# Squaring schedule with a period of three over all 64 remaining units, and the Rayleigh quotient moved from the attention loop into the tail

A Trainium2 kernel in raw Bass, reviewed for correctness before it was run.

## The reference

~~~python
import numpy as np
import jax
import jax.numpy as jnp
def _softmax(x, axis=-1):
    return jax.nn.softmax(x, axis=axis)
def _gelu(x):
    return jax.nn.gelu(x, approximate=True)
def _silu(x):
    return jax.nn.silu(x)
def _sigmoid(x):
    return jax.nn.sigmoid(x)
def _layernorm(x, axis=-1, eps=1e-05):
    m = jnp.mean(x, axis=axis, keepdims=True)
    v = jnp.var(x, axis=axis, keepdims=True)
    return (x - m) / jnp.sqrt(v + eps)
def _scatter_add(tgt, idx, src, axis=0):
    return tgt.at[idx].add(src)
def _segment_sum(src, seg, n):
    return jax.ops.segment_sum(src, seg, n)
kernel_name = 'mk_perceiver_d1_seqx_r8_a4fb94'
def setup_inputs(seed: int=0):
    np.random.seed(seed)
    _w = jnp.asarray
    def _rec_inputs():
        import jax
        import jax.numpy as jnp
        _rk = jax.random.key(seed)
        x = -0.0002928 + 1 * jax.random.normal(jax.random.fold_in(_rk, 1), (4, 128, 128), jnp.float32)
        _lenS = 128 - jax.random.randint(jax.random.fold_in(_rk, 7), (4,), 0, max(1, 128 // 4) + 1, jnp.int32)
        _lenS2 = 2048 - jax.random.randint(jax.random.fold_in(_rk, 8), (4,), 0, max(1, 2048 // 4) + 1, jnp.int32)
        _ctx_1024P = jax.random.normal(jax.random.fold_in(_rk, 11), (4, 16, 128), jnp.float32)
        _ctx_1024c = jax.random.dirichlet(jax.random.fold_in(_rk, 511), 0.3 * jnp.ones((16,), jnp.float32), (4, 2048))
        _ctx_1024t = jnp.einsum('bsk,bkd->bsd', _ctx_1024c, _ctx_1024P)
        _ctx_1024t = _ctx_1024t * jax.lax.rsqrt(jnp.mean(jnp.square(_ctx_1024t)) + 1e-12) * 0.953939
        ctx_1024 = -1.39393e-06 + 0.999914 * (_ctx_1024t + 0.3 * jax.random.normal(jax.random.fold_in(_rk, 611), (4, 2048, 128), jnp.float32))
        _validS = jnp.arange(128)[None, :] < _lenS[:, None]
        _validS2 = jnp.arange(2048)[None, :] < _lenS2[:, None]
        _causal = jnp.tril(jnp.ones((128, 128), dtype=bool))
        mask_1x1xSxS2_ff0 = jnp.where(jnp.ones((1, 1, 128, 2048), dtype=bool), 0.0, -1000000000.0).astype(jnp.float32)
        return (x, ctx_1024, mask_1x1xSxS2_ff0)
    x, ctx_1024, mask_1x1xSxS2_ff0 = _rec_inputs()
    def _L0_xattn_setup():
        import jax, jax.numpy as jnp
        import numpy as np
        D_MODEL = 128
        N_HEADS = 16
        HEAD_DIM = D_MODEL // N_HEADS
        key = jax.random.key(seed)
        ks = jax.random.split(key, 12)
        B, S = (2, 256)
        s = 1.0 / np.sqrt(D_MODEL)
        return {'Q': jax.random.normal(ks[0], (B, S, D_MODEL), jnp.float32), 'K': jax.random.normal(ks[1], (B, S, D_MODEL), jnp.float32), 'V': jax.random.normal(ks[2], (B, S, D_MODEL), jnp.float32), 'mask': jnp.zeros((1, 1, S, S), jnp.float32), 'Wq': jax.random.normal(ks[3], (D_MODEL, D_MODEL), jnp.float32) * s, 'bq': jnp.zeros((D_MODEL,), jnp.float32), 'Wk': jax.random.normal(ks[4], (D_MODEL, D_MODEL), jnp.float32) * s, 'bk': jnp.zeros((D_MODEL,), jnp.float32), 'Wv': jax.random.normal(ks[5], (D_MODEL, D_MODEL), jnp.float32) * s, 'bv': jnp.zeros((D_MODEL,), jnp.float32), 'Wo': jax.random.normal(ks[6], (D_MODEL, D_MODEL), jnp.float32) * s, 'bo': jnp.zeros((D_MODEL,), jnp.float32)}
    _L0_xattn_all = _L0_xattn_setup()
    _L0_xattn_in = {k: v for k, v in _L0_xattn_all.items() if k in ('Wq', 'bq', 'Wk', 'bk', 'Wv', 'bv', 'Wo', 'bo')}
    del _L0_xattn_all
    def _L0_attn_setup():
        import jax, jax.numpy as jnp
        import numpy as np
        import math
        EPS_A = 0.0001
        EPS = 1e-12
        def _l2_bounded(W, bound=1.0):
            sigma = jnp.linalg.svd(W, compute_uv=False)[0]
            return W / jnp.maximum(sigma / bound, 1.0)
        B, T, D = (4, 512, 128)
        N, D_out = (128, 128)
        key = jax.random.key(seed)
        ks = jax.random.split(key, 4)
        u = jax.random.normal(ks[0], (B, T, D), jnp.float32)
        W_in = 0.02 * jax.random.normal(ks[1], (N, D), jnp.float32)
        W_out = 0.02 * jax.random.normal(ks[2], (D_out, N), jnp.float32)
        Wp = 0.02 * jax.random.normal(ks[3], (3 * N, D), jnp.float32)
        bp = jnp.zeros((3 * N,), jnp.float32)
        rho, delta0 = (0.99, 1.0)
        alpha0 = -math.log(rho) / delta0
        alpha_log = jnp.full((N,), math.log(math.expm1(alpha0)), jnp.float32)
        delta_bias = jnp.full((N,), math.log(math.expm1(delta0)), jnp.float32)
        log_gamma = jnp.array(0.0, jnp.float32)
        return dict(u=u, W_in=W_in, W_out=W_out, Wp=Wp, bp=bp, alpha_log=alpha_log, delta_bias=delta_bias, log_gamma=log_gamma)
    _L0_attn_all = _L0_attn_setup()
    _L0_attn_in = {k: v for k, v in _L0_attn_all.items() if k in ('W_in', 'W_out', 'Wp', 'bp', 'alpha_log', 'delta_bias', 'log_gamma')}
    del _L0_attn_all
    def _L0_ffn_setup():
        import jax, jax.numpy as jnp
        import numpy as np
        def _binarize(w):
            alpha = jax.lax.stop_gradient(jnp.mean(jnp.abs(w), axis=1, keepdims=True))
            bw = alpha * jnp.sign(w)
            return w + jax.lax.stop_gradient(bw - w)
        key = jax.random.key(seed)
        k1, k2, k3, k4, k5 = jax.random.split(key, 5)
        D, H = (128, 512)
        x = jax.random.normal(k1, (64, 196, D), dtype=jnp.float32)
        w1 = jax.random.normal(k2, (H, D), dtype=jnp.float32) * 0.02
        b1 = jax.random.normal(k3, (H,), dtype=jnp.float32) * 0.02
        w2 = jax.random.normal(k4, (D, H), dtype=jnp.float32) * 0.02
        b2 = jax.random.normal(k5, (D,), dtype=jnp.float32) * 0.02
        return {'x': x, 'w1': w1, 'b1': b1, 'w2': w2, 'b2': b2}
    _L0_ffn_all = _L0_ffn_setup()
    _L0_ffn_in = {k: v for k, v in _L0_ffn_all.items() if k in ('w1', 'b1', 'w2', 'b2')}
    del _L0_ffn_all
    return {'x': x, 'ctx_1024': ctx_1024, 'mask_1x1xSxS2_ff0': mask_1x1xSxS2_ff0, 'L0_xattn_Wq': _L0_xattn_in['Wq'], 'L0_xattn_bq': _L0_xattn_in['bq'], 'L0_xattn_Wk': _L0_xattn_in['Wk'], 'L0_xattn_bk': _L0_xattn_in['bk'], 'L0_xattn_Wv': _L0_xattn_in['Wv'], 'L0_xattn_bv': _L0_xattn_in['bv'], 'L0_xattn_Wo': _L0_xattn_in['Wo'], 'L0_xattn_bo': _L0_xattn_in['bo'], 'L0_attn_W_in': _L0_attn_in['W_in'], 'L0_attn_W_out': _L0_attn_in['W_out'], 'L0_attn_Wp': _L0_attn_in['Wp'], 'L0_attn_bp': _L0_attn_in['bp'], 'L0_attn_alpha_log': _L0_attn_in['alpha_log'], 'L0_attn_delta_bias': _L0_attn_in['delta_bias'], 'L0_attn_log_gamma': _L0_attn_in['log_gamma'], 'L0_ffn_w1': _L0_ffn_in['w1'], 'L0_ffn_b1': _L0_ffn_in['b1'], 'L0_ffn_w2': _L0_ffn_in['w2'], 'L0_ffn_b2': _L0_ffn_in['b2']}
def reference(x, ctx_1024, mask_1x1xSxS2_ff0, L0_xattn_Wq, L0_xattn_bq, L0_xattn_Wk, L0_xattn_bk, L0_xattn_Wv, L0_xattn_bv, L0_xattn_Wo, L0_xattn_bo, L0_attn_W_in, L0_attn_W_out, L0_attn_Wp, L0_attn_bp, L0_attn_alpha_log, L0_attn_delta_bias, L0_attn_log_gamma, L0_ffn_w1, L0_ffn_b1, L0_ffn_w2, L0_ffn_b2):
    import jax
    import jax.numpy as jnp
    def _L0_xattn_ref(Q, K, V, mask, Wq, bq, Wk, bk, Wv, bv, Wo, bo):
        import jax, jax.numpy as jnp
        import numpy as np
        D_MODEL = 128
        N_HEADS = 16
        HEAD_DIM = D_MODEL // N_HEADS
        B, Sq, _ = Q.shape
        Sk = K.shape[1]
        q = (Q @ Wq.T + bq).reshape(B, Sq, N_HEADS, HEAD_DIM).transpose(0, 2, 1, 3)
        k = (K @ Wk.T + bk).reshape(B, Sk, N_HEADS, HEAD_DIM).transpose(0, 2, 1, 3)
        v = (V @ Wv.T + bv).reshape(B, Sk, N_HEADS, HEAD_DIM).transpose(0, 2, 1, 3)
        scores = jnp.einsum('bhqd,bhkd->bhqk', q, k) / jnp.sqrt(jnp.asarray(HEAD_DIM, q.dtype))
        scores = scores + mask
        attn = jax.nn.softmax(scores, axis=-1)
        out = jnp.einsum('bhqk,bhkd->bhqd', attn, v)
        out = out.transpose(0, 2, 1, 3).reshape(B, Sq, D_MODEL)
        return out @ Wo.T + bo
    def _L0_attn_ref(u, W_in, W_out, Wp, bp, alpha_log, delta_bias, log_gamma):
        import jax, jax.numpy as jnp
        import numpy as np
        import math
        EPS_A = 0.0001
        EPS = 1e-12
        def _l2_bounded(W, bound=1.0):
            sigma = jnp.linalg.svd(W, compute_uv=False)[0]
            return W / jnp.maximum(sigma / bound, 1.0)
        Win_n = _l2_bounded(W_in)
        Wout_n = _l2_bounded(W_out)
        u_scaled = jnp.exp(log_gamma) * jnp.einsum('btd,nd->btn', u, Win_n)
        raw = jnp.einsum('btd,kd->btk', u, Wp) + bp
        delta_raw, b_raw, c_raw = jnp.split(raw, 3, axis=-1)
        delta = jax.nn.softplus(delta_raw + delta_bias)
        alpha = jax.nn.softplus(alpha_log)
        a = jnp.minimum(jnp.exp(-delta * alpha), 1.0 - EPS_A)
        b = jnp.tanh(b_raw)
        c = jnp.tanh(c_raw)
        p = a * a + c * c
        r = b * b
        q = a * b
        disc = (p - r) * (p - r) + 4.0 * q * q
        lam_max = 0.5 * (p + r + jnp.sqrt(disc + EPS))
        sigma = jnp.sqrt(lam_max + EPS)
        scale = jnp.maximum(sigma, 1.0)
        a = a / scale
        b = b / scale
        c = c / scale
        bu = b * u_scaled
        def combine(left, right):
            a1, b1 = left
            a2, b2 = right
            return (a2 * a1, a2 * b1 + b2)
        a_p, b_p = jax.lax.associative_scan(combine, (a, bu), axis=1)
        z_bt = jnp.concatenate([jnp.zeros_like(b_p[:, :1]), b_p[:, :-1]], axis=1)
        y_hat = c * z_bt
        y = jnp.einsum('btn,on->bto', y_hat, Wout_n)
        return y
    def _L0_ffn_ref(x, w1, b1, w2, b2):
        import jax, jax.numpy as jnp
        import numpy as np
        def _binarize(w):
            alpha = jax.lax.stop_gradient(jnp.mean(jnp.abs(w), axis=1, keepdims=True))
            bw = alpha * jnp.sign(w)
            return w + jax.lax.stop_gradient(bw - w)
        bw1 = _binarize(w1)
        h = jnp.einsum('bsd,hd->bsh', x, bw1) + b1
        h = jax.nn.gelu(h, approximate=False)
        bw2 = _binarize(w2)
        out = jnp.einsum('bsh,dh->bsd', h, bw2) + b2
        return out
    x = x + _L0_xattn_ref(_layernorm(x, axis=-1), ctx_1024, ctx_1024, mask_1x1xSxS2_ff0, L0_xattn_Wq, L0_xattn_bq, L0_xattn_Wk, L0_xattn_bk, L0_xattn_Wv, L0_xattn_bv, L0_xattn_Wo, L0_xattn_bo)
    x = x + _L0_attn_ref(_layernorm(x, axis=-1), L0_attn_W_in, L0_attn_W_out, L0_attn_Wp, L0_attn_bp, L0_attn_alpha_log, L0_attn_delta_bias, L0_attn_log_gamma)
    x = x + _L0_ffn_ref(_layernorm(x, axis=-1), L0_ffn_w1, L0_ffn_b1, L0_ffn_w2, L0_ffn_b2)
    return x
_drawn_inputs = setup_inputs
def setup_inputs(seed=0):
    import zlib
    import numpy as np
    out = dict(_drawn_inputs(seed))
    spreads = {'L0_xattn_bq': (0.0, 0.376),
     'L0_xattn_bk': (0.0, 0.8),
     'L0_xattn_bv': (0.0, 0.1),
     'L0_xattn_bo': (0.0, 0.1),
     'L0_attn_bp': (0.0, 0.8),
     'L0_attn_alpha_log': (-4.595119953155518, 0.6),
     'L0_attn_delta_bias': (0.5413248538970947, 0.6)}
    factors = {'L0_attn_W_in': 5.559,
     'L0_attn_W_out': 5.318,
     'L0_attn_Wp': 5.494,
     'L0_ffn_b1': 8.0,
     'L0_ffn_b2': 3.169}
    for name, (base, spread) in spreads.items():
        noise = np.random.default_rng([zlib.crc32(name.encode()), seed]).standard_normal(out[name].shape)
        drawn = base * np.exp(spread * noise) if base else spread * noise
        out[name] = jnp.asarray(drawn.astype(out[name].dtype))
    for name, factor in factors.items():
        out[name] = (out[name] * factor).astype(out[name].dtype)
    return out
~~~

## The kernel before

This version passed the check below.

Parts that the change does not touch are left out, as marked.

~~~python
import concourse.bass as bass
from concourse import mybir
from contextlib import ExitStack
import math
F32 = mybir.dt.float32
BF16 = mybir.dt.bfloat16
I32 = mybir.dt.int32
ALU = mybir.AluOpType
ACT = mybir.ActivationFunctionType
AX = mybir.AxisListType
P = 128
HEAD_COLS = 9
SQUARINGS = 24
SQ_PERIOD = 4
TINY = 1e-36
LN_EPS = 1e-5
EPS = 1e-12
EPS_A = 1e-4
TWO_ONES = 1.0019378662109375
def perceiver_block(nc, x, ctx_in, mask, Wq, bq, Wk, bk, Wv, bv, Wo, bo, W_in, W_out, Wp, bp,
                    alpha_log, delta_bias, log_gamma, w1, b1, w2, b2, ident_in, gather_in, head_rows_in, out):
    B, T, D = x.shape
    KEYS = ctx_in.shape[1]
    HEADS = 16
    HD = D // HEADS
    PAIRS = HEADS // 2
    CHUNKS = KEYS // 512
    KT = KEYS // P
    HID = w1.shape[0]
    HB = HID // P
    TOK = B * T
    UNITS = B * PAIRS * CHUNKS
    ALL_PAIRS = B * PAIRS
    ALL_CHUNKS = B * CHUNKS
    EARLY = CHUNKS
    FIRST = 2 * CHUNKS
    CTX_SLOTS = 6
    LEAD = 8
    WARM_UP = 7
    WARM_LN2, WARM_Y, WARM_Y0, WARM_LN3 = 8, 16, 6, 8
    SQUARE_UNITS = 64
    RAY_UNITS = SQUARE_UNITS + 2 * SQUARINGS
    assert (T, D, CHUNKS, B, HD) == (128, 128, 4, 4, 8)
    PARTS = 3
    TRIPLE = HD * PARTS
    ROWS = 2 * TRIPLE + HD
    ALL_ROWS = ROWS + PARTS
    HALF_ROWS = 64
    LOADS = 16 * 4
    BK, BQ, BV, ALPHA, DBIAS, BP0, B1_0, VECS = 0, 1, 2, 3, 4, 5, 8, 12
    ctx = ExitStack()
    with ctx:
        def sb(name, shape, dt=F32):
            return ctx.enter_context(nc.sbuf_tensor(name, shape, dt))
        sems = {}
        def sem(name):
            sems[name] = ctx.enter_context(nc.semaphore(name))
# ... lines 58 to 60 left out
        gather = sb("gather", [P, 2 * HEAD_COLS])
        ones = sb("ones", [P, P])
        x_sb = sb("x_sb", [P, B, D])
        w_kv = sb("w_kv", [P, 3, D])
# ... lines 65 to 69 left out
        W_IN, W_OUT, W_O, W_P = 0, 1, 2, 3
# ... lines 71 to 120 left out
        ps = ctx.enter_context(nc.psum_tensor("ps", [P, 8, 512], F32))
# ... lines 122 to 126 left out
        STATE = q32[:, :]
        q_dram = nc.dram_tensor("q_rows_dram", (PAIRS, 2, HALF_ROWS, TOK), BF16, kind="Internal").ap()
        k_dram = nc.dram_tensor("k_parts_dram", (B, D, PARTS, KEYS), BF16, kind="Internal").ap()
# ... lines 130 to 174 left out
        HALF = TOK // 2
        halves = (range(0, B // 2), range(B // 2, B))
        TURN, PROJ = 2, 1
        RAW_DELTA, RAW_BC, RAW_U = 3, 0, 1
        Y, HIDDEN, OUT = 3, 0, 3
# ... lines 180 to 184 left out
        def store_k(eng, n):
            b, c = divmod(n, CHUNKS)
            eng.dma_start(k_dram[b, :, :, 512 * c:512 * c + 512], k_parts[:, :, 512 * n:512 * n + 512]
                          ).then_inc(k_stored[b % 2] if b else k_first[c], 16)
        def load_half_pair(eng, i, h, keys, loaded):
            b, p = divmod(i, PAIRS)
# ... lines 191 to 214 left out
        def _(sp):
# ... lines 216 to 254 left out
            for i in range(4, ALL_PAIRS):
                if i % PAIRS == 0:
                    sp.wait_ge(k_stored[i // PAIRS % 2], 16 * CHUNKS * (2 if i // PAIRS == 3 else 1))
                load_pair(i)
                if i == 5:
# ... lines 260 to 283 left out
        def _(pe):
# ... lines 285 to 324 left out
            pe.wait_ge(once("qT_ready"), 2)
            pe.matmul(ps[:, 2, 0:P], kvT[:, 2, :], xnT[:, 0:T], start=True, stop=True).then_inc(once("q_done"), 1)
            turn_ctx(1, 3)
            pe.wait_ge(r1_ready, 1)
# ... lines 329 to 363 left out
            def scores_allowed(u):
# ... lines 365 to 371 left out
                elif c == 0:
                    if i < 4:
                        pe.wait_ge(second_heads[min(i, 2) + 1], LOADS // 2 if i == 1 else LOADS)
                    pe.wait_ge(k_rows_loaded[i % 4], LOADS * (i // 4) + (LOADS // 2 if i % 4 else 0))
                    if i == PAIRS:
                        pe.wait_ge(once("q_loaded"), 16 * 4)
# ... lines 378 to 429 left out
            def turn_max(i):
                pe.wait_ge(split_step, 4 * i + 4)
                return pe.matmul(ps[:, 7 if i else 6, 128:128 + P], max_cols[:, i % 2, :], ident_bf[:, :], start=True, stop=True)
            def side_taken(i):
                wait(pe, o_copied, i)
                wait(pe, q_max_ready, min(i + 2, ALL_PAIRS))
            def side_turns(i):
                if i > 0:
                    t = turn_out(i - 1)
# ... lines 439 to 441 left out
            def side_prep(n, at, i):
                m = n - FIRST
                if at == 0:
                    wait(pe, v_half_ready, 2 * m)
                    if n == ALL_CHUNKS - 1:
                        pe.wait_ge(pow_ready, 1)
                        pe.wait_ge(once("gram_ready"), 1)
                    turn_ctx(7, n)
# ... lines 450 to 488 left out
            def turn_binary(half):
# ... lines 490 to 492 left out
                t.then_inc(once("w_turned"), 1)
            def sum_norms(norms):
                pe.wait_ge(once("ones_ready"), 2)
                pe.wait_ge(fro_ready, 2 * norms + 2)
                pe.matmul(ps[:, 7, 0:2], ones[:, :], fro[:, :], start=True, stop=True).then_inc(fro_summed, 1)
            def square(k):
                pe.wait_ge(pow_ready, k + 1)
                for w in range(2):
                    t = pe.matmul(ps[:, 7, P * w:P * w + P], power[:, k % 2, w, :], power[:, k % 2, w, :],
                                  start=True, stop=True)
                t.then_inc(sq_done, 1)
            def side_squares(g, i):
                m, at = divmod(g - SQUARE_UNITS, 8)
                k = SQ_PERIOD * m
                if at == 0:
                    pe.wait_ge(fro_inv_ready, 2 * m + 1)
                    square(k)
                elif at == 1:
                    pe.wait_ge(pow_ready, k + 2)
                    side_turns(i)
                elif at == 2:
                    side_taken(i)
                    square(k + 1)
                elif at == 3:
                    square(k + 2)
                elif at == 4:
                    square(k + 3)
                elif at == 5:
                    pe.wait_ge(pow_ready, k + 5)
                    side_turns(i)
                elif at == 6 and m in (0, 1, 3, 4):
                    side_taken(i)
                    if m == 0:
                        pe.wait_ge(ld["w"], 32)
                        turn_weights(0, 4)
                    elif m == 1:
                        turn_vectors()
                        turn_weights(4, 2)
                    else:
                        turn_binary(m - 3)
                elif at == 7 and k + SQ_PERIOD < SQUARINGS:
                    if m < 2:
                        pe.wait_ge(once("wT_ready"), m + 1)
                    elif m > 2:
                        pe.wait_ge(once("wT_ready"), m)
                    else:
                        side_taken(i)
                    sum_norms(m + 1)
            def side_last(g, i):
                at = g - RAY_UNITS
                if at == 0:
                    side_taken(i - 1)
                    pe.wait_ge(pow_ready, SQUARINGS + 1)
                    for w in range(2):
                        t = pe.matmul(ps[:, 7, P * w:P * w + P], gram[:, w, :], power[:, 0, w, :],
                                      start=True, stop=True)
                    t.then_inc(once("ray_done"), 1)
                elif at % CHUNKS == 1:
                    if at == 1:
                        pe.wait_ge(once("ray_ready"), 4)
                    else:
                        side_taken(i - 1)
                        pe.wait_ge(once("norm_step"), 1 if at > 5 else 0)
                    side_turns(i)
                elif at == 6:
                    side_taken(i)
                    pe.matmul(ps[:, 7, 0:4], ones[:, :], ray[:, :], start=True, stop=True
                              ).then_inc(once("ray_summed"), 1)
            def early_turn(n):
                pe.wait_ge(ctxT_ready, n)
                turn_ctx(4, n)
            def early_k(n):
                pe.wait_ge(k32_ready, n - EARLY)
                project_k(5, n)
            def early_v(n):
                pe.wait_ge(v_ready, n)
                project_v(7, n)
            def attend(masked):
# ... lines 571 to 599 left out
                for g in range(UNITS):
                    i = g // CHUNKS
                    ahead = g + LEAD < UNITS
                    if ahead:
                        scores_allowed(g + LEAD)
                        half_scores(g + LEAD, 1, masked)
                    if g + 1 < UNITS:
                        keyscores(g + 1, 0, masked)
                    if ahead:
                        half_scores(g + LEAD, 0, masked).then_inc(scores_ready, 1)
                    if g + 1 < UNITS:
                        keyscores(g + 1, 1, masked)
                    pv(g)
                    if g == 0:
                        pe.wait_ge(q_max_ready, 1)
                    if g < SQUARE_UNITS:
                        side_prep(FIRST + g // 8, g % 8, i)
                    elif g < RAY_UNITS:
                        side_squares(g, i)
                    else:
                        side_last(g, i)
                side_taken(ALL_PAIRS - 1)
                turn_out(ALL_PAIRS - 1).then_inc(turned, 1)
            def turn_half(h, src, s):
                for b in halves[h]:
                    t = turn(bank(h, TURN)[:, P * (b % 2):P * (b % 2) + P], src[:, b, :])
                t.then_inc(s, 1)
            def by_token(h, at, lhsT, rhs, s):
                for b in halves[h]:
                    t = pe.matmul(bank(h, at)[:, P * (b % 2):P * (b % 2) + P], lhsT[:, P * b:P * b + P], rhs,
                                  start=True, stop=True)
                t.then_inc(s, 1)
            def finish():
                pe.wait_ge(o_ready, B)
                for h in range(2):
                    turn_half(h, o_nat, once("oN_turned"))
                for h in range(2):
                    pe.wait_ge(once("oNT_ready"), h + 1)
                    by_token(h, PROJ, xnT, wT[:, W_O, :], once("attn_done"))
                keep_busy(TURN, WARM_LN2)
                for h in range(2):
                    pe.wait_ge(once("ln_ready"), 2 * h + 2)
                    turn_half(h, xn, once("ln_turned"))
                for h in range(2):
                    pe.wait_ge(once("lnT_ready"), h + 1)
                    pe.matmul(bank(h, RAW_DELTA)[:, 0:HALF], wT[:, W_P, :], xnT[:, cols(h)], start=True, stop=True
                              ).then_inc(once("ssm_done"), 1)
                for h in range(2):
                    for i in range(2):
                        t = pe.matmul(bank(h, RAW_BC)[:, HALF * i:HALF * i + HALF], wT[:, W_P + 1 + i, :],
                                      xnT[:, cols(h)], start=True, stop=True)
                    t.then_inc(once("ssm_done"), 1)
                for h in range(2):
                    pe.matmul(bank(h, RAW_U)[:, 0:HALF], wT[:, W_IN, :], xnT[:, cols(h)], start=True, stop=True
                              ).then_inc(once("ssm_done"), 1)
                pe.wait_ge(once("scale_ready"), 1)
                keep_busy(TURN, WARM_Y)
                for h in range(2):
                    pe.wait_ge(once("yhat_ready"), h + 1)
                    by_token(h, Y, q_r1, wT[:, W_OUT, :], once("y_done"))
                    keep_busy(TURN, WARM_LN3 if h else WARM_Y0)
                for h in range(2):
                    pe.wait_ge(once("ln_ready"), B + 2 * h + 2)
                    turn_half(h, xn, once("ln_turned"))
                for h in range(2):
                    pe.wait_ge(once("lnT_ready"), 2 + h + 1)
                    for i in range(HB):
                        t = pe.matmul(bank(h, HIDDEN + i // 2)[:, HALF * (i % 2):HALF * (i % 2) + HALF], w1T[:, i, :],
                                      xnT[:, cols(h)], start=True, stop=True)
                        if i % 2 == 1:
                            t.then_inc(once("h_done"), 1)
                for h in range(2):
                    for i in range(HB):
                        pe.wait_ge(once("gelu_ready"), HB * h + i + 1)
                        for b in halves[h]:
                            t = pe.matmul(bank(h, OUT)[:, P * (b % 2):P * (b % 2) + P],
                                          probs[:, i, 0, P * b:P * b + P], w2T[:, i, :],
                                          start=(i == 0 and b % 2 == 0), stop=(i == HB - 1), skip_group_check=True)
                    t.then_inc(once("mlp_done"), 1)
            pe.wait_ge(once("k_ones_ready"), 1)
# ... lines 680 to 688 left out
        def _(act):
# ... lines 690 to 762 left out
            def side_prep(n, at):
# ... lines 764 to 767 left out
                elif at in (2, 3):
# ... lines 769 to 771 left out
                    act.activation(k_32[:, n % 4, half], ps[:, 7, half], ACT.Identity, bias=vec[:, BK:BK + 1]
                                   ).then_inc(k32_ready, 1)
                elif at == 7 and n == ALL_CHUNKS - 2:
                    act.wait_ge(sq_done, 1)
                    for dst, s in ((gram[:, :, :], once("gram_ready")), (power[:, 0, :, :], pow_ready)):
                        copy(dst.rearrange("p w d -> p (w d)"), ps[:, 7, 0:2 * P], s)
                elif at in (4, 6):
                    act.wait_ge(v_done, FIRST + 2 * m + (at - 2) // 2)
                    copy(v_heads(4 * n + at - 4, 2),
                         ps[:, 7, P * (at - 4):P * (at - 2)].rearrange("p (t m) -> p t m", m=HD), v_half_ready)
            def take_square(k):
                act.wait_ge(sq_done, k + 2)
                if k % SQ_PERIOD == 0:
                    act.wait_ge(fro_inv_ready, 2 * (k // SQ_PERIOD) + 2)
                    for w in range(2):
                        t = act.activation(power[:, (k + 1) % 2, w, :], ps[:, 7, P * w:P * w + P], ACT.Identity,
                                           scale=fro_inv[:, w:w + 1])
                        if w == 0:
                            t.then_inc(once("pow_half"), 1)
                    t.then_inc(pow_ready, 1)
                else:
                    copy(power[:, (k + 1) % 2, :, :].rearrange("p w d -> p (w d)"), ps[:, 7, 0:2 * P], pow_ready)
            def side_squares(g):
                m, at = divmod(g - SQUARE_UNITS, 8)
                if at in (0, 2, 3, 4):
                    take_square(SQ_PERIOD * m + (0, 0, 1, 2, 3)[at])
                elif at == 6 and m == 0:
                    act.wait_ge(once("w_turned"), 1)
                    copy(wT[:, 0:4, :].rearrange("p a d -> p (a d)"), ps[:, 7, :], once("wT_ready"))
                elif at == 6 and m == 1:
                    act.wait_ge(once("w_turned"), 2)
                    copy(wT[:, 4:6, :].rearrange("p a d -> p (a d)"), ps[:, 7, 0:2 * P], once("vec_ready"))
                    copy(vec[:, 2:VECS], ps[:, 7, 3 * P + 2:3 * P + VECS], once("wT_ready"))
                elif at == 6 and m == 3:
                    act.wait_ge(once("w_turned"), 3)
                    copy(w1T[:, :, :].rearrange("p a d -> p (a d)"), ps[:, 7, :], once("wT_ready"))
                elif at == 6 and m == 4:
                    act.wait_ge(once("w_turned"), 4)
                    copy(w2T[:, :, :].rearrange("p a d -> p (a d)"), ps[:, 7, :], once("wT_ready"))
            for g in range(UNITS):
                exp_unit(g)
                if g == 8:
                    act.wait_ge(ld["rows"], 16 * 4)
                    act.activation(sv[:, 3:4], log_gain[:, :], ACT.Exp).then_inc(once("alpha_step"), 1)
                if g > 0 and g % CHUNKS == 0:
                    copy_out(g // CHUNKS - 1)
                if 0 < g <= SQUARE_UNITS:
                    side_prep(FIRST + (g - 1) // 8, (g - 1) % 8)
                elif SQUARE_UNITS < g <= RAY_UNITS:
                    side_squares(g - 1)
            copy_out(ALL_PAIRS - 1)
            act.activation(sv[:, 0:1], vec[:, ALPHA:ALPHA + 1], ACT.Abs).then_inc(once("alpha_step"), 1)
            act.wait_ge(once("alpha_step"), 2)
            act.activation(sv[:, 1:2], sv[:, 0:1], ACT.Exp, scale=-1.0).then_inc(once("alpha_step"), 1)
            for h in range(2):
                act.wait_ge(once("oN_turned"), h + 1)
# ... lines 828 to 840 left out
            act.wait_ge(once("alpha_step"), 3)
            act.activation(sv[:, 2:3], sv[:, 1:2], ACT.Ln, bias=1.0).then_inc(once("alpha_step"), 1)
            for h in range(2):
                act.wait_ge(once("exp_ready"), h + 1)
# ... lines 845 to 883 left out
        def _(gp):
            gp.memset(ones[:, :], 1.0).then_inc(once("ones_ready"), 1)
            gp.memset(neg_half[:, :], -0.5).then_inc(once("ones_ready"), 1)
            def root_inv_halves(norm):
                for h in range(2):
                    two = slice(2 * h, 2 * h + 2)
# ... lines 890 to 910 left out
            def split_k(n, step):
# ... lines 912 to 914 left out
                if step == 0:
                    gp.wait_ge(k32_ready, m + 1 if n < FIRST else FIRST - EARLY + 2 * (n - FIRST) + 2)
                    gp.tensor_copy(k_parts[:, 0, keys], k_all).then_inc(split_k_step, 1)
                elif step == 1:
# ... lines 919 to 930 left out
            def binarise(c, half):
# ... lines 932 to 936 left out
                elif c == 1:
# ... lines 938 to 941 left out
                    else:
                        a = w_abs[:, HB:HB + 1].unsqueeze(2).broadcast_to((P, HB, D))
                    gp.tensor_tensor(w_bin[:, sl, :], w_sgn[:, sl, :], a, ALU.mult).then_inc(step, 1)
                elif c == 2:
                    gp.wait_ge(step, 2 + half + 1)
# ... lines 947 to 974 left out
            for i in range(ALL_PAIRS):
# ... lines 976 to 985 left out
                n = FIRST + (i - 4) // 2
                if i >= 4 and n < ALL_CHUNKS:
                    for step in range(2 * (i % 2), 2 * (i % 2) + 2):
                        split_k(n, step)
                if 20 <= i < 24:
                    binarise(i - 20, 0)
                    binarise(i - 20, 1)
                if 24 <= i < 24 + B:
                    if i == 24:
                        gp.wait_ge(ld["rows"], 16 * 4)
                        gp.wait_ge(ld["x"], 16)
                        gp.wait_ge(ld["x_rest"], 16)
                    gp.tensor_tensor(x_bo[:, i - 24, :], x_sb[:, i - 24, :], bo_rows[:, :], ALU.add
                                     ).then_inc(once("x_bo_ready"), 1)
            gp.wait_ge(once("norm_step"), 2)
            gp.tensor_tensor(norm_inv[:, :], norm_inv[:, :], neg_half[:, 0:2], ALU.pow).then_inc(once("norm_ready"), 1)
            root_inv_halves(0)
            for h in range(2):
                gp.wait_ge(once("inv_ready"), h + 1)
                gp.tensor_tensor(G_CS[:, cols(h)], G_C[:, cols(h)], G_INV[:, cols(h)], ALU.mult
                                 ).then_inc(once("c_scaled"), 1)
            root_inv_halves(1)
        @block.vector
        def _(dve):
            def moments(batches):
                s = once("xn_step")
# ... lines 1012 to 1018 left out
                dve.wait_ge(s, done + 2 * n)
                dve.tensor_scalar(var_eps[:, first:first + n], mv[:, first:first + n, 1], LN_EPS, None, ALU.add
                                  ).then_inc(once("xn_var"), 1)
            def normalise_x(batches, group):
                dve.wait_ge(once("xn_rstd"), group + 1)
                for b in batches:
                    dve.tensor_scalar(xn[:, b, :], x_sb[:, b, :], mv[:, b, 0:1], rstd[:, b:b + 1],
                                      ALU.subtract, ALU.mult).then_inc(once("xn_ready"), 1)
            dve.memset(k_rows[:, :, :].rearrange("r s n -> r (s n)").bitcast(F32), TWO_ONES
                       ).then_inc(once("k_ones_ready"), 1)
# ... lines 1029 to 1064 left out
            def mask_magnitude():
                dve.wait_ge(ld["mask"], 16)
                for half in range(2):
                    dve.tensor_reduce(mask_abs[:, half:half + 1], mask_sb[:, KEYS // 2 * half:KEYS // 2 * (half + 1)],
                                      AX.X, ALU.max, apply_absolute_value=True).then_inc(once("mask_abs_ready"), 1)
            def flag_mask():
                dve.wait_ge(once("mask_summed"), 1)
# ... lines 1072 to 1081 left out
            def sum_squares(slot):
                for w in range(2):
                    dve.tensor_tensor_reduce(sq_junk[:, w, :], power[:, slot, w, :], power[:, slot, w, :],
                                             1.0, 0.0, ALU.mult, ALU.add, fro[:, w:w + 1]).then_inc(fro_ready, 1)
            def invert_norms(norms):
                dve.wait_ge(fro_summed, norms + 1)
                dve.tensor_scalar(fro_inv[:, :], ps[:, 7, 0:2], TINY, None, ALU.max).then_inc(fro_inv_ready, 1)
                dve.wait_ge(fro_inv_ready, 2 * norms + 1)
                dve.reciprocal(fro_inv[:, :], fro_inv[:, :]).then_inc(fro_inv_ready, 1)
            dve.wait_ge(ld["x"], 16)
# ... lines 1092 to 1099 left out
            for n in range(1, EARLY):
                rest_k(n)
            mask_magnitude()
            flag_mask()
            dve.wait_ge(ld["x_rest"], 16)
            moments((1, 2, 3))
            def rayleigh():
                dve.wait_ge(once("ray_done"), 1)
                for w in range(2):
                    dve.tensor_tensor_reduce(sq_junk[:, w, :], ps[:, 7, P * w:P * w + P], power[:, 0, w, :],
                                             1.0, 0.0, ALU.mult, ALU.add, ray[:, w:w + 1]
                                             ).then_inc(once("ray_ready"), 1)
                dve.wait_ge(once("ray_ready"), 2)
                for w in range(2):
                    dve.tensor_tensor_reduce(sq_junk[:, w, :], power[:, 0, w, :], power[:, 0, w, :],
                                             1.0, 0.0, ALU.mult, ALU.add, ray[:, 2 + w:3 + w]
                                             ).then_inc(once("ray_ready"), 1)
            def norms():
                dve.wait_ge(once("ray_summed"), 1)
                dve.tensor_scalar(ray_all[:, :], ps[:, 7, 0:4], TINY, None, ALU.max).then_inc(once("ray_all_ready"), 1)
                dve.wait_ge(once("ray_all_ready"), 1)
                dve.reciprocal(fro_inv[:, :], ray_all[:, 2:4]).then_inc(once("ray_inv"), 1)
                dve.wait_ge(once("ray_inv"), 1)
                dve.tensor_tensor(norm_inv[:, :], ray_all[:, 0:2], fro_inv[:, :], ALU.mult
                                  ).then_inc(once("norm_step"), 1)
                dve.wait_ge(once("norm_step"), 1)
                dve.tensor_scalar(norm_inv[:, :], norm_inv[:, :], 1.0, None, ALU.max).then_inc(once("norm_step"), 1)
            def max_unit(u):
                i, c = divmod(u, CHUNKS)
# ... lines 1129 to 1131 left out
                bank = 2 * (u % 2)
                dve.tensor_reduce(pmax[:, i % 2, :, c], ps[:, bank:bank + 2, :], AX.X, ALU.max
                                  ).then_inc(pmax_ready, 1)
            def neg_max(i):
                dve.wait_ge(pmax_ready, CHUNKS * i + CHUNKS)
                wait(dve, split_step, 4 * (i - 1))
                dve.tensor_reduce(negmax[:, i % 2, :], pmax[:, i % 2, :, :], AX.X, ALU.max, negate=True
                                  ).then_inc(negmax_ready, 1)
            def add_max(i):
                dve.wait_ge(turned, i + 1)
                wait(dve, keyscores_ready, 2 * CHUNKS * (i - 1))
                dve.tensor_tensor(q_max[:, i % 2, :], ps[:, 7 if i else 6, 128:128 + P], q_all[:, i % PAIRS, i // PAIRS, :],
                                  ALU.add
                                  ).then_inc(q_max_ready, 1)
# ... lines 1146 to 1151 left out
            def normalise(b):
# ... lines 1153 to 1156 left out
                dve.tensor_tensor(o_nat[:, b, :].rearrange("q (h m) -> q h m", h=HEADS),
                                  o[:, :, 0:HD], rden[:, :].unsqueeze(2).broadcast_to((P, HEADS, HD)), ALU.mult
                                  ).then_inc(o_ready, 1)
            def side(g):
                i = g // CHUNKS
                if g % CHUNKS == 1:
                    if i + 1 < ALL_PAIRS:
                        add_max(i + 1)
                    if i > 0:
                        copy_out(i - 1)
                        if i % PAIRS == 0:
                            normalise(i // PAIRS - 1)
                at = g - SQUARE_UNITS
                m = at // 8
                if g == SQUARE_UNITS - 4:
                    dve.wait_ge(pow_ready, 1)
                    sum_squares(0)
                elif g == SQUARE_UNITS - 1:
                    invert_norms(0)
                elif 0 <= at and m < SQUARINGS // SQ_PERIOD - 1:
                    if at % 8 == 5:
                        dve.wait_ge(pow_ready, SQ_PERIOD * (m + 1) + 1)
                        sum_squares(0)
                    elif at % 8 == 7:
                        invert_norms(m + 1)
                elif g == RAY_UNITS:
                    rayleigh()
                elif g == RAY_UNITS + 6:
                    norms()
            normalise_x((1, 2, 3), 1)
            for u in range(UNITS):
                max_unit(u)
                if u == 9:
                    split_q(rest_tokens, 4)
                elif u == 11:
                    split_q_rest(rest_tokens, 4)
                elif u in (42, 44):
                    weight_sums((u - 42) // 2)
# ... lines 1195 to 1205 left out
                if u >= LEAD:
                    side(u - LEAD)
            for g in range(UNITS - LEAD, UNITS):
                side(g)
            copy_out(ALL_PAIRS - 1)
            normalise(B - 1)
            dve.memset(q_r1[:, :].rearrange("p (b t) -> p b t", b=B)[:, :, 0:1], 0.0
                       ).then_inc(once("first_step_ready"), 1)
            dve.wait_ge(once("wT_ready"), 2)
            dve.tensor_tensor(sv[:, 5:6], vec[:, BP0:BP0 + 1], vec[:, DBIAS:DBIAS + 1], ALU.add
                              ).then_inc(once("small_ready"), 1)
            dve.wait_ge(once("norm_ready"), 1)
            dve.tensor_tensor(sv[:, 7:8], sv[:, 3:4], norm_inv[:, 0:1], ALU.mult).then_inc(once("gain_ready"), 1)
            def by_half(a, h):
                return a[:, 2 * h:2 * h + 2, :].rearrange("p b d -> p (b d)")
            def layernorm_halves(norm, add, producer):
                s = once("ln_step")
                for h in range(2):
                    done = 8 * norm + 4 * h
                    dve.wait_ge(once(producer), h + 1)
                    add(h).then_inc(once("ln_in"), 1)
                    dve.wait_ge(once("ln_in"), 2 * norm + h + 1)
# ... lines 1228 to 1232 left out
                    dve.wait_ge(s, done + 4)
                    dve.tensor_scalar(var_eps[:, 2 * h:2 * h + 2], mv[:, 2 * h:2 * h + 2, 1], LN_EPS, None, ALU.add
                                      ).then_inc(once("ln_var"), 1)
                for h in range(2):
                    dve.wait_ge(once("ln_rstd"), 2 * norm + h + 1)
                    for b in halves[h]:
                        dve.tensor_scalar(xn[:, b, :], x_sb[:, b, :], mv[:, b, 0:1], rstd[:, b:b + 1],
                                          ALU.subtract, ALU.mult).then_inc(once("ln_ready"), 1)
            own_steps = [0]
            def each(s, op, *waits):
                before_this = own_steps[0]
                for h in range(2):
                    for name in waits:
                        if name == "own":
                            dve.wait_ge(once("own_step"), before_this - 1 + h)
                        else:
                            dve.wait_ge(once(name), h + 1)
                    op(h, cols(h)).then_inc(once("own_step" if s == "own" else s), 1)
                    if s == "own":
                        own_steps[0] += 1
            dve.wait_ge(once("x_bo_ready"), B)
            layernorm_halves(0, lambda h: dve.tensor_tensor(
                by_half(x_sb, h), bank(h, PROJ)[:, 0:HALF], by_half(x_bo, h), ALU.add), "attn_done")
            each("own", lambda h, t: dve.tensor_scalar(DELTA[:, t], bank(h, RAW_DELTA)[:, 0:HALF], sv[:, 5:6], 0.0,
                                                       ALU.add, ALU.max), "abs_ready")
            dve.wait_ge(once("alpha_step"), 4)
            dve.tensor_scalar(sv[:, 6:7], vec[:, ALPHA:ALPHA + 1], 0.0, sv[:, 2:3], ALU.max, ALU.add
                              ).then_inc(once("small_step"), 1)
            dve.wait_ge(once("small_step"), 1)
            dve.tensor_scalar(sv[:, 4:5], sv[:, 6:7], -1.0, None, ALU.mult).then_inc(once("small_ready"), 1)
            each("delta_ready", lambda h, t: dve.tensor_tensor(DELTA[:, t], DELTA[:, t], SP_LN[:, t], ALU.add),
                 "own", "sp_ln_ready")
            each("a_ready", lambda h, t: dve.tensor_scalar(G_A[:, t], G_A0[:, t], 1.0 - EPS_A, None, ALU.min), "a0_ready")
            each("own", lambda h, t: dve.tensor_tensor(G_P[:, t], G_A[:, t], G_A[:, t], ALU.mult), "a_ready")
            each("p_ready", lambda h, t: dve.tensor_tensor(G_P[:, t], G_P[:, t], G_CC[:, t], ALU.add),
                 "own", "cc_ready")
            for h in range(2):
                dve.wait_ge(once("tanh_ready"), 2 + h + 1)
                dve.tensor_tensor(G_Q[:, cols(h)], G_A[:, cols(h)], G_B[:, cols(h)], ALU.mult
                                  ).then_inc(once("ab_ready"), 1)
            each("own", lambda h, t: dve.tensor_tensor(G_D[:, t], G_P[:, t], G_R[:, t], ALU.subtract),
                 "p_ready", "r_ready")
            each("own", lambda h, t: dve.tensor_tensor(G_D[:, t], G_D[:, t], G_D[:, t], ALU.mult), "own")
            each("disc_ready", lambda h, t: dve.scalar_tensor_tensor(G_D[:, t], G_D[:, t], EPS, G_Q[:, t],
                                                                     ALU.add, ALU.add), "own", "q_ready")
            each("s_ready", lambda h, t: dve.tensor_tensor(G_S[:, t], G_P[:, t], G_R[:, t], ALU.add))
            dve.wait_ge(once("gain_ready"), 1)
            def scale_input(h):
                dve.wait_ge(once("ssm_done"), 4 + h + 1)
                dve.scalar_tensor_tensor(U_S[:, cols(h)], bank(h, RAW_U)[:, 0:HALF], sv[:, 7:8], G_B[:, cols(h)],
                                         ALU.mult, ALU.mult).then_inc(once("u_ready"), 1)
            each("own", lambda h, t: dve.tensor_tensor(G_L[:, t], G_S[:, t], G_D[:, t], ALU.add),
                 "s_ready", "disc_root")
            each("own", lambda h, t: dve.tensor_scalar(G_L[:, t], G_L[:, t], 0.5, EPS, ALU.mult, ALU.add),
                 "own")
            each("lam_ready", lambda h, t: dve.tensor_scalar(G_L[:, t], G_L[:, t], 1.0, None, ALU.max), "own")
            for h in range(2):
                scale_input(h)
            by_t = lambda a, h: a[:, cols(h)].rearrange("p (b t) -> p b t", t=T)
            def outputs(h):
# ... lines 1293 to 1295 left out
                dve.tensor_tensor(by_t(q_r1, h)[:, :, 1:T], by_t(G_CS, h)[:, :, 1:T], by_t(STATE, h)[:, :, 0:T - 1],
                                  ALU.mult).then_inc(once("yhat_ready"), 1)
            for h in range(2):
                t = cols(h)
# ... lines 1300 to 1303 left out
                dve.wait_ge(once("inv_ready"), h + 1)
                dve.tensor_tensor(G_A[:, t], G_A[:, t], G_INV[:, t], ALU.mult).then_inc(once("a_scaled"), 1)
                dve.wait_ge(once("u_ready"), h + 1)
                dve.tensor_tensor(U_S[:, t], U_S[:, t], G_INV[:, t], ALU.mult).then_inc(once("u_scaled"), 1)
                dve.wait_ge(once("a_scaled"), h + 1)
                dve.wait_ge(once("u_scaled"), h + 1)
# ... lines 1310 to 1322 left out
_INS = ['x', 'ctx_1024', 'mask_1x1xSxS2_ff0', 'L0_xattn_Wq', 'L0_xattn_bq', 'L0_xattn_Wk', 'L0_xattn_bk',
# ... lines 1324 to 1326 left out
def kernel(**inputs):
# ... lines 1328 to 1339 left out
    for name in _INS + list(consts):
# ... lines 1341 to 1344 left out
        args.append(nc.dram_tensor(f"in_{name}_dram", a.shape, _mybir.dt.from_np(a.dtype),
                                   kind="ExternalInput").ap())
    args.append(nc.dram_tensor("out_0_dram", (4, 128, 128), _mybir.dt.float32, kind="ExternalOutput").ap())
# ... lines 1348 to 1351 left out
~~~

## The change

The spectral norms of `W_in` and `W_out` come from 24 repeated squarings of their Gram matrices, run beside the attention units. The change does three squarings per eight units instead of four, so the chain fills units 64 to 127 evenly and is renormalised every third squaring. The Rayleigh products, their sums and the norm arithmetic leave the attention loop. They now run in the finishing phase, in banks `RAW_BC` and `TURN`, while the second layernorm and the gates are computed. GpSimd takes the layernorm root first and the norm root after it.

~~~diff
--- before.py
+++ after.py
@@ -10,9 +10,9 @@
 AX = mybir.AxisListType
 P = 128
 HEAD_COLS = 9
 SQUARINGS = 24
-SQ_PERIOD = 4
+SQ_PERIOD = 3
 TINY = 1e-36
 LN_EPS = 1e-5
 EPS = 1e-12
 EPS_A = 1e-4
@@ -38,9 +38,9 @@
     LEAD = 8
     WARM_UP = 7
     WARM_LN2, WARM_Y, WARM_Y0, WARM_LN3 = 8, 16, 6, 8
     SQUARE_UNITS = 64
-    RAY_UNITS = SQUARE_UNITS + 2 * SQUARINGS
+    RAY_UNITS = UNITS
     assert (T, D, CHUNKS, B, HD) == (128, 128, 4, 4, 8)
     PARTS = 3
     TRIPLE = HD * PARTS
     ROWS = 2 * TRIPLE + HD
@@ -512,14 +512,12 @@
                     side_turns(i)
                 elif at == 2:
                     side_taken(i)
                     square(k + 1)
-                elif at == 3:
+                elif at == 4:
                     square(k + 2)
-                elif at == 4:
-                    square(k + 3)
                 elif at == 5:
-                    pe.wait_ge(pow_ready, k + 5)
+                    pe.wait_ge(pow_ready, k + 4)
                     side_turns(i)
                 elif at == 6 and m in (0, 1, 3, 4):
                     side_taken(i)
                     if m == 0:
@@ -529,36 +527,26 @@
                         turn_vectors()
                         turn_weights(4, 2)
                     else:
                         turn_binary(m - 3)
-                elif at == 7 and k + SQ_PERIOD < SQUARINGS:
+                elif at == 7 and k + SQ_PERIOD == SQUARINGS:
+                    side_taken(i)
+                elif at == 7:
                     if m < 2:
                         pe.wait_ge(once("wT_ready"), m + 1)
-                    elif m > 2:
+                    elif m in (3, 4):
                         pe.wait_ge(once("wT_ready"), m)
                     else:
                         side_taken(i)
                     sum_norms(m + 1)
-            def side_last(g, i):
-                at = g - RAY_UNITS
-                if at == 0:
-                    side_taken(i - 1)
-                    pe.wait_ge(pow_ready, SQUARINGS + 1)
-                    for w in range(2):
-                        t = pe.matmul(ps[:, 7, P * w:P * w + P], gram[:, w, :], power[:, 0, w, :],
-                                      start=True, stop=True)
-                    t.then_inc(once("ray_done"), 1)
-                elif at % CHUNKS == 1:
-                    if at == 1:
-                        pe.wait_ge(once("ray_ready"), 4)
-                    else:
-                        side_taken(i - 1)
-                        pe.wait_ge(once("norm_step"), 1 if at > 5 else 0)
-                    side_turns(i)
-                elif at == 6:
-                    side_taken(i)
-                    pe.matmul(ps[:, 7, 0:4], ones[:, :], ray[:, :], start=True, stop=True
-                              ).then_inc(once("ray_summed"), 1)
+            def rayleigh_products():
+                pe.wait_ge(pow_ready, SQUARINGS + 1)
+                for w in range(2):
+                    t = pe.matmul(ps[:, RAW_BC, P * w:P * w + P], gram[:, w, :], power[:, 0, w, :], start=True, stop=True)
+                t.then_inc(once("ray_done"), 1)
+            def sum_rays():
+                pe.wait_ge(once("ray_ready"), 4)
+                pe.matmul(ps[:, TURN, 0:4], ones[:, :], ray[:, :], start=True, stop=True).then_inc(once("ray_summed"), 1)
             def early_turn(n):
                 pe.wait_ge(ctxT_ready, n)
                 turn_ctx(4, n)
             def early_k(n):
@@ -613,12 +601,10 @@
                     if g == 0:
                         pe.wait_ge(q_max_ready, 1)
                     if g < SQUARE_UNITS:
                         side_prep(FIRST + g // 8, g % 8, i)
-                    elif g < RAY_UNITS:
+                    else:
                         side_squares(g, i)
-                    else:
-                        side_last(g, i)
                 side_taken(ALL_PAIRS - 1)
                 turn_out(ALL_PAIRS - 1).then_inc(turned, 1)
             def turn_half(h, src, s):
                 for b in halves[h]:
@@ -635,24 +621,27 @@
                     turn_half(h, o_nat, once("oN_turned"))
                 for h in range(2):
                     pe.wait_ge(once("oNT_ready"), h + 1)
                     by_token(h, PROJ, xnT, wT[:, W_O, :], once("attn_done"))
+                rayleigh_products()
                 keep_busy(TURN, WARM_LN2)
                 for h in range(2):
                     pe.wait_ge(once("ln_ready"), 2 * h + 2)
                     turn_half(h, xn, once("ln_turned"))
                 for h in range(2):
                     pe.wait_ge(once("lnT_ready"), h + 1)
                     pe.matmul(bank(h, RAW_DELTA)[:, 0:HALF], wT[:, W_P, :], xnT[:, cols(h)], start=True, stop=True
                               ).then_inc(once("ssm_done"), 1)
+                pe.wait_ge(once("ray_ready"), 2)
                 for h in range(2):
                     for i in range(2):
                         t = pe.matmul(bank(h, RAW_BC)[:, HALF * i:HALF * i + HALF], wT[:, W_P + 1 + i, :],
                                       xnT[:, cols(h)], start=True, stop=True)
                     t.then_inc(once("ssm_done"), 1)
                 for h in range(2):
                     pe.matmul(bank(h, RAW_U)[:, 0:HALF], wT[:, W_IN, :], xnT[:, cols(h)], start=True, stop=True
                               ).then_inc(once("ssm_done"), 1)
+                sum_rays()
                 pe.wait_ge(once("scale_ready"), 1)
                 keep_busy(TURN, WARM_Y)
                 for h in range(2):
                     pe.wait_ge(once("yhat_ready"), h + 1)
@@ -792,10 +781,10 @@
                 else:
                     copy(power[:, (k + 1) % 2, :, :].rearrange("p w d -> p (w d)"), ps[:, 7, 0:2 * P], pow_ready)
             def side_squares(g):
                 m, at = divmod(g - SQUARE_UNITS, 8)
-                if at in (0, 2, 3, 4):
-                    take_square(SQ_PERIOD * m + (0, 0, 1, 2, 3)[at])
+                if at in (0, 2, 4):
+                    take_square(SQ_PERIOD * m + at // 2)
                 elif at == 6 and m == 0:
                     act.wait_ge(once("w_turned"), 1)
                     copy(wT[:, 0:4, :].rearrange("p a d -> p (a d)"), ps[:, 7, :], once("wT_ready"))
                 elif at == 6 and m == 1:
@@ -996,11 +985,11 @@
                         gp.wait_ge(ld["x"], 16)
                         gp.wait_ge(ld["x_rest"], 16)
                     gp.tensor_tensor(x_bo[:, i - 24, :], x_sb[:, i - 24, :], bo_rows[:, :], ALU.add
                                      ).then_inc(once("x_bo_ready"), 1)
+            root_inv_halves(0)
             gp.wait_ge(once("norm_step"), 2)
             gp.tensor_tensor(norm_inv[:, :], norm_inv[:, :], neg_half[:, 0:2], ALU.pow).then_inc(once("norm_ready"), 1)
-            root_inv_halves(0)
             for h in range(2):
                 gp.wait_ge(once("inv_ready"), h + 1)
                 gp.tensor_tensor(G_CS[:, cols(h)], G_C[:, cols(h)], G_INV[:, cols(h)], ALU.mult
                                  ).then_inc(once("c_scaled"), 1)
@@ -1105,9 +1094,9 @@
             moments((1, 2, 3))
             def rayleigh():
                 dve.wait_ge(once("ray_done"), 1)
                 for w in range(2):
-                    dve.tensor_tensor_reduce(sq_junk[:, w, :], ps[:, 7, P * w:P * w + P], power[:, 0, w, :],
+                    dve.tensor_tensor_reduce(sq_junk[:, w, :], ps[:, RAW_BC, P * w:P * w + P], power[:, 0, w, :],
                                              1.0, 0.0, ALU.mult, ALU.add, ray[:, w:w + 1]
                                              ).then_inc(once("ray_ready"), 1)
                 dve.wait_ge(once("ray_ready"), 2)
                 for w in range(2):
@@ -1115,9 +1104,9 @@
                                              1.0, 0.0, ALU.mult, ALU.add, ray[:, 2 + w:3 + w]
                                              ).then_inc(once("ray_ready"), 1)
             def norms():
                 dve.wait_ge(once("ray_summed"), 1)
-                dve.tensor_scalar(ray_all[:, :], ps[:, 7, 0:4], TINY, None, ALU.max).then_inc(once("ray_all_ready"), 1)
+                dve.tensor_scalar(ray_all[:, :], ps[:, TURN, 0:4], TINY, None, ALU.max).then_inc(once("ray_all_ready"), 1)
                 dve.wait_ge(once("ray_all_ready"), 1)
                 dve.reciprocal(fro_inv[:, :], ray_all[:, 2:4]).then_inc(once("ray_inv"), 1)
                 dve.wait_ge(once("ray_inv"), 1)
                 dve.tensor_tensor(norm_inv[:, :], ray_all[:, 0:2], fro_inv[:, :], ALU.mult
@@ -1178,12 +1167,8 @@
                         dve.wait_ge(pow_ready, SQ_PERIOD * (m + 1) + 1)
                         sum_squares(0)
                     elif at % 8 == 7:
                         invert_norms(m + 1)
-                elif g == RAY_UNITS:
-                    rayleigh()
-                elif g == RAY_UNITS + 6:
-                    norms()
             normalise_x((1, 2, 3), 1)
             for u in range(UNITS):
                 max_unit(u)
                 if u == 9:
@@ -1213,10 +1198,8 @@
                        ).then_inc(once("first_step_ready"), 1)
             dve.wait_ge(once("wT_ready"), 2)
             dve.tensor_tensor(sv[:, 5:6], vec[:, BP0:BP0 + 1], vec[:, DBIAS:DBIAS + 1], ALU.add
                               ).then_inc(once("small_ready"), 1)
-            dve.wait_ge(once("norm_ready"), 1)
-            dve.tensor_tensor(sv[:, 7:8], sv[:, 3:4], norm_inv[:, 0:1], ALU.mult).then_inc(once("gain_ready"), 1)
             def by_half(a, h):
                 return a[:, 2 * h:2 * h + 2, :].rearrange("p b d -> p (b d)")
             def layernorm_halves(norm, add, producer):
                 s = once("ln_step")
@@ -1252,10 +1235,12 @@
                         own_steps[0] += 1
             dve.wait_ge(once("x_bo_ready"), B)
             layernorm_halves(0, lambda h: dve.tensor_tensor(
                 by_half(x_sb, h), bank(h, PROJ)[:, 0:HALF], by_half(x_bo, h), ALU.add), "attn_done")
+            rayleigh()
             each("own", lambda h, t: dve.tensor_scalar(DELTA[:, t], bank(h, RAW_DELTA)[:, 0:HALF], sv[:, 5:6], 0.0,
                                                        ALU.add, ALU.max), "abs_ready")
+            norms()
             dve.wait_ge(once("alpha_step"), 4)
             dve.tensor_scalar(sv[:, 6:7], vec[:, ALPHA:ALPHA + 1], 0.0, sv[:, 2:3], ALU.max, ALU.add
                               ).then_inc(once("small_step"), 1)
             dve.wait_ge(once("small_step"), 1)
@@ -1275,8 +1260,10 @@
             each("own", lambda h, t: dve.tensor_tensor(G_D[:, t], G_D[:, t], G_D[:, t], ALU.mult), "own")
             each("disc_ready", lambda h, t: dve.scalar_tensor_tensor(G_D[:, t], G_D[:, t], EPS, G_Q[:, t],
                                                                      ALU.add, ALU.add), "own", "q_ready")
             each("s_ready", lambda h, t: dve.tensor_tensor(G_S[:, t], G_P[:, t], G_R[:, t], ALU.add))
+            dve.wait_ge(once("norm_ready"), 1)
+            dve.tensor_tensor(sv[:, 7:8], sv[:, 3:4], norm_inv[:, 0:1], ALU.mult).then_inc(once("gain_ready"), 1)
             dve.wait_ge(once("gain_ready"), 1)
             def scale_input(h):
                 dve.wait_ge(once("ssm_done"), 4 + h + 1)
                 dve.scalar_tensor_tensor(U_S[:, cols(h)], bank(h, RAW_U)[:, 0:HALF], sv[:, 7:8], G_B[:, cols(h)],
~~~

## The check

The check is the build for the chip, then a run in the instruction-level simulator with its race detector on. The run must end, and the outputs must be finite and agree with the reference within bounds. The ways it can end:

A. it passes
B. a data race: two accesses to the same memory (SBUF, PSUM or DRAM) that nothing orders, a PSUM bank conflict among them
C. a semaphore race: a wait that different increments can meet, or an increment or clear that is not ordered with a wait and can change what the wait sees
D. deadlock or hang: instructions wait on each other for ever, whether the build finds the cycle, the simulator stops, or the run times out
E. NaN or inf turns up in an output or on the way
F. wrong values: finite, but they differ from the reference by more than the check allows
G. a read of memory that was never written or still holds another tile's data, or an access out of bounds
H. the build refuses the kernel: no space, an operand or instruction that the hardware rules do not allow, or a check of the builder such as low-precision accumulation
I. the chip stops the program with an error

## The review, before the run

**Schedule counts.** 24/3 = 8 periods of 8 units cover g = 64..127, which equals `UNITS`.
- ACT calls `take_square(SQ_PERIOD * m + at // 2)` at 0, 2 and 4. Its last call is k = 23 at g = 125, so `pow_ready` ends at 25, as `rayleigh_products` expects.
- `fro_ready` is 2 per norm over 8 norms, against waits of `2 * norms + 2`. `fro_inv_ready` is 2 per norm, against `2m+1` and `2m+2`.
- `wT_ready` waits 1, 2, 3, 4 at m = 0, 1, 3, 4 match the four copies. Periods 2, 5 and 6 use `side_taken(i)`. Safe.

**Bank 7.** `square(k+2)` waits `pow_ready` k+3, so ACT has read the previous product. The turns at 5 wait k+4. `side_taken` precedes the next overwrite, and `square(k)` at 0 waits `fro_inv_ready` 2m+1. Safe.

**Bank 0 in the tail.** PE starts `finish` behind `o_ready`, so score readers are done. DVE's first Rayleigh pass raises `ray_ready` to 2, and PE waits for that before the `RAW_BC` matmuls. Safe.

**Bank 2.** `sum_rays` follows the `lnT_ready` waits. The later `keep_busy(TURN, WARM_Y)` sits behind `scale_ready`. Its producer is not shown, but by its name it follows `lam_ready`, which DVE raises after `norms()`. Probably safe.

**Deadlock.** GpSimd now runs `root_inv_halves(0)` before waiting `norm_step` 2, which is required because DVE reaches `norms()` only after the layernorm. `ray_done`, `ray_ready`, `ray_summed`, `norm_ready` and `gain_ready` form no visible cycle.

**Power slots: least trust.** `square(k)` reads `power[:, k % 2]` and `take_square(k)` writes `power[:, (k + 1) % 2]`. With a period of 4, every normalised k was even, so `sum_squares(0)` always measured the right matrix. With a period of 3, k = 3, 9, 15 and 21 are odd and A_k lies in slot 1. DVE still does
`dve.wait_ge(pow_ready, SQ_PERIOD * (m + 1) + 1)` then `sum_squares(0)`.
At m = 0 it therefore measures A_2, not A_3. This is ordered: slot 0 is next written by `take_square(3)`, which waits `fro_inv_ready` 4, and that follows this read. So it is no race, only the wrong operand.

**Does the scale matter?** The Rayleigh quotient does not depend on scale unless the matrix underflows. Let a_k be the top eigenvalue of A_k and r_k = ||A_k||_F²/a_k².
- For a 128×128 Gaussian weight, the Gram's top eigenvalue is about 3.9 in units where the mean is 1. That gives r_0 ≈ 256/15 ≈ 17 and r_2 ≈ 3.6.
- a_1 ≈ 1/17, a_2 ≈ 3.5e-3, a_3 ≈ 1.2e-5.
- With A_2's norm, a_4 = a_3²/(a_2² r_2) ≈ 3.4e-6 instead of order 1.
- Then a_5 ≈ 1.1e-11 and a_6 ≈ 1.3e-22.

At k = 6 the slot is right, but the squared norm is about 1e-44. Entries near 1e-24 have products near 1e-48, below the smallest fp32 subnormal. PSUM receives zeros and `fro_inv` is clamped to 1e36 by `TINY`, so A_7 is 0 and stays 0. If a few subnormals survived, a_7 would be about 1e-8, a_9 about 1e-31, and squaring at k = 9 would vanish anyway.

**Consequence.** The Rayleigh sums are 0, so `ray_all` is `TINY` in all four columns. The ratio is 1, `max(..., 1.0)` leaves 1, and no weight is scaled. True sigmas are about 0.02·5.559·22.3 ≈ 2.5 and 0.02·5.318·22.3 ≈ 2.4. The scan branch comes out about 5.9 times too large, finite, and feeds the residual and the FFN. 1/`TINY` = 1e36 is finite, so no NaN or inf arises.

**Shapes and dtypes.** The moved matmuls keep their operands. `power[:, 0]` is correct for the final k = 24.

Chances: A 3%, B 4%, C 1%, D 3%, E 2%, F 85%, G 1%, H 0.5%, I 0.5%.

Forecast: F.

## The result

The version gave wrong values.

~~~text
output 0 (4, 128, 128): relative error 5.143e-01 (under 2e-2 is asked for); farthest at (0, 95, 107): -6.750319480895996 for -3.4320595264434814
~~~

## The repair

A later version passed the same check. Against the failing version:

~~~diff
--- before.py
+++ after.py
@@ -1159,19 +1159,19 @@
                 m = at // 8
                 if g == SQUARE_UNITS - 4:
                     dve.wait_ge(pow_ready, 1)
                     sum_squares(0)
                 elif g == SQUARE_UNITS - 1:
                     invert_norms(0)
                 elif 0 <= at and m < SQUARINGS // SQ_PERIOD - 1:
                     if at % 8 == 5:
                         dve.wait_ge(pow_ready, SQ_PERIOD * (m + 1) + 1)
-                        sum_squares(0)
+                        sum_squares(SQ_PERIOD * (m + 1) % 2)
                     elif at % 8 == 7:
                         invert_norms(m + 1)
             normalise_x((1, 2, 3), 1)
             for u in range(UNITS):
                 max_unit(u)
                 if u == 9:
                     split_q(rest_tokens, 4)
                 elif u == 11:
                     split_q_rest(rest_tokens, 4)
~~~

## Why

**The fault.** The Gram-power chain alternates between two slots. `square(k)` multiplies `power[:, k % 2, w, :]` by itself, and `take_square(k)` stores A_(k+1) in `power[:, (k + 1) % 2, ...]`. So A_k lies in slot k % 2.

With `SQ_PERIOD = 4`, every renormalised k (0, 4, 8, ...) was even, and the constant in `sum_squares(0)` was right. With `SQ_PERIOD = 3`, the renormalised k are 0, 3, 6, ..., 21. At k = 3, 9, 15 and 21, which are m = 0, 2, 4 and 6 in `side`, A_k is in slot 1. DVE still runs `dve.wait_ge(pow_ready, SQ_PERIOD * (m + 1) + 1)` followed by `sum_squares(0)`.

At m = 0 the wait is for 4, so A_3 is complete in slot 1. Slot 0 still holds A_2, because its next writer is `take_square(3)`, which waits for `fro_inv_ready` to reach 4. The read is ordered and the memory is written; only the operand is wrong. This fits a report of wrong values and not of a race.

**The arithmetic** (estimates for a 128×128 Gaussian weight). Let a_k be the top eigenvalue of A_k.
- The first norm is right: a_1 ≈ 1/17, a_2 ≈ 3.5e-3, a_3 ≈ 1.2e-5.
- A_4 = A_3² should be divided by ||A_3||² and is divided by ||A_2||², which is far larger. So a_4 ≈ 3e-6 where order 1 was due.
- Two plain squarings give a_5 ≈ 1e-11 and a_6 ≈ 1e-22.
- At k = 6 the slot is right, but the squared norm is about 1e-44 and the single products about 1e-48, at or below the end of fp32. `TINY` caps the inverse at 1e36, and the chain falls to zero then or a few squarings later.

With A_24 = 0 all four columns of `ray` are 0. `ray_all` becomes `TINY`, its ratio is 1, and `max(..., 1.0)` keeps 1. Both weights then go unscaled, although their true spectral norms are near 2.5 and 2.4. The scan branch comes out too large by a factor near 6 and stays finite. The tool's -6.75 against -3.43 and relative error of 0.514 are consistent with that.

**The repair.** The only changed line is `sum_squares(SQ_PERIOD * (m + 1) % 2)`. Python evaluates it as (SQ_PERIOD * (m + 1)) % 2, the slot of the A_k about to be squared: 1 for k = 3, 9, 15, 21 and 0 for k = 6, 12, 18. The divisor then belongs to its matrix and the chain stays in range: by the same estimates the smallest matrix, A_3, has a squared norm near 1e-10, far above `TINY`.

This cures the cause. The slot just measured is not overwritten early: A_3's slot is next written by `take_square(4)`, which lies behind `take_square(3)` and so behind `fro_inv_ready` 4. Neither the move of the Rayleigh work into the tail nor the new order on GpSimd is touched by the repair, and both pass with it.

**Not settled.** No intermediate value is printed, so the exact squaring at which the chain reaches zero, and how subnormals are treated on the way, are estimates. The line that applies the norm of `W_out` is left out, so the factor near 6 is not confirmed term by term.

## On a chip

Yes: the wrong slot is chosen by the code itself, so the chip would divide by the same wrong norm and return finite wrong outputs with no error from this fault. This rests on the code and on the Trainium skill's "TensorE: Matmul & The Clock Gate" and "VectorE: DVE Perf Modes", which give fp32 accumulation and fp32 internal arithmetic; how the chip treats subnormals on the way is not shown.

## The review in hindsight

The review named both the cause and the letter. The deciding step was writing down the slot of each A_k as k % 2 and checking the constant in `sum_squares(0)` against the new period: "With a period of 3, k = 3, 9, 15 and 21 are odd and A_k lies in slot 1."

It then closed off the race by finding slot 0's next writer. It also did not stop at "the Rayleigh quotient does not depend on scale", which would have led to a forecast of a pass. It followed the magnitudes to k = 6 and saw the underflow, then followed the zero through `TINY` and the clamp to 1.

One figure rests on the reference and not on a printed line: "about 5.9 times too large" multiplies both norms, as the reference divides by both, but the line where the kernel applies the norm of `W_out` is left out of the listing. The forecast did not depend on the figure.

## What to carry to other kernels

When a period or trip count changes in a loop with alternating buffers, list the slot that holds each value on every trip, and look for literal slot numbers that were right only because the old period was even. Correct semaphore counts do not help: here every wait was met and the wrong buffer was read in perfect order. Where the final result is independent of scale, still follow the magnitudes, because a wrong normaliser in a repeated squaring can underflow to zero within a few steps. Then see what a floor such as `TINY` turns that zero into, since it can hide it as a plausible finite value.
